# A change to a kernel

A Trainium2 kernel in Tile. Each change is traced through the code before it is run; then its result is given, and at the end why.

## The inputs

From the reference program:

~~~python
kernel_name = 'mk_adj_preln_d2_adj_256_6af9d3'
~~~

The reference program's inputs, by name, type and shape:

~~~text
x: float32 [128, 128, 256]
adj: float32 [128, 128, 128]
L0_gnn_weight: float32 [256, 256]
L0_gnn_bias: float32 [256]
L1_gnn_fc_w: float32 [256, 2048]
L1_gnn_fc_b: float32 [2048]
L1_gnn_q_w: float32 [256, 1]
L1_gnn_q_b: float32 [1]
L1_gnn_k_w: float32 [256, 1]
L1_gnn_k_b: float32 [1]
L1_gnn_fp_w: float32 [2048, 256]
L1_gnn_fp_b: float32 [256]
~~~

## The kernel

This version passes the check below.

~~~python
from contextlib import ExitStack
import concourse.bass as bass
import concourse.tile as tile
from concourse import mybir
from concourse.bass import ts
from concourse.masks import make_identity
from concourse._compat import with_exitstack
FP = mybir.dt.float32
AF = mybir.ActivationFunctionType
ALU = mybir.AluOpType
AX = mybir.AxisListType
PSUM = bass.MemoryType.PSUM
P = 128
D = 256
NC = D // P
H = 8
HD = H * D
GB = 4
Q = 32
NB = P // Q
NEG = -1000000000.0
EPS = 1e-5
@with_exitstack
def gnn_then_gat_kernel(
    ctx: ExitStack,
    tc: tile.TileContext,
    x: bass.AP,
    adj: bass.AP,
    w0: bass.AP,
    b0: bass.AP,
    fc_w: bass.AP,
    fc_b: bass.AP,
    q_w: bass.AP,
    q_b: bass.AP,
    k_w: bass.AP,
    k_b: bass.AP,
    fp_w: bass.AP,
    fp_b: bass.AP,
    out: bass.AP,
):
    nc = tc.nc
    NG = x.shape[0] // GB
    const = ctx.enter_context(tc.tile_pool(name="const", bufs=1))
    io = ctx.enter_context(tc.tile_pool(name="io", bufs=2))
    ident = const.tile([P, P], FP, name="ident")
    make_identity(nc, ident)
    eps = const.tile([P, 1], FP, name="eps")
    nc.vector.memset(eps, EPS)
    gp = ctx.enter_context(tc.tile_pool(name="group", bufs=2))
    at = ctx.enter_context(tc.tile_pool(name="attention", bufs=2))
    small = ctx.enter_context(tc.tile_pool(name="small", bufs=3))
    ps_m = ctx.enter_context(tc.tile_pool(name="ps_m", bufs=6, space=PSUM))
    ps_o = ctx.enter_context(tc.tile_pool(name="ps_o", bufs=1, space=PSUM))
    def load(g):
        xg = io.tile([P, GB, D], FP, name="xg", tag="xg")
        nc.sync.dma_start(xg, x[ts(g, GB)].rearrange("b n d -> n b d"))
        ag = io.tile([P, GB, P], FP, name="ag", tag="ag")
        nc.sync.dma_start(ag, adj[ts(g, GB)].rearrange("b n m -> n b m"))
        return xg, ag
    first = load(0)
    w0_sb = const.tile([P, NC, D], FP, name="w0_sb")
    nc.sync.dma_start(w0_sb, w0.rearrange("(c p) o -> p c o", p=P))
    b0_bc = const.tile([P, D], FP, name="b0_bc")
    nc.sync.dma_start(b0_bc, b0.partition_broadcast(P))
    fpb_bc = const.tile([P, D], FP, name="fpb_bc")
    wts = const.tile([P, 7, H, P], FP, name="wts")
    wt = [wts[:, m] for m in range(7)]
    wqk = const.tile([P, NC, Q], FP, name="wqk")
    nc.gpsimd.memset(wqk, 0.0)
    mq = const.tile([P, 1], FP, name="mq")
    mk = const.tile([P, 1], FP, name="mk")
    lb = const.tile([P, 1], FP, name="lb")
    rb = const.tile([P, 1], FP, name="rb")
    heads = const.tile([P, H], FP, name="heads")
    setup = ExitStack()
    sp = setup.enter_context(tc.tile_pool(name="setup", bufs=1))
    NK = HD // P
    ROWS = NK + 2 * NC
    rows_in = sp.tile([ROWS, P], FP, name="rows_in")
    nc.sync.dma_start(rows_in[0:NK], fc_b.rearrange("(k p) -> k p", p=P))
    nc.sync.dma_start(rows_in[NK : NK + NC], q_w.rearrange("(c p) o -> c (p o)", p=P))
    nc.sync.dma_start(rows_in[NK + NC : ROWS], k_w.rearrange("(c p) o -> c (p o)", p=P))
    fcw = sp.tile([P, NC, HD], FP, name="fcw")
    for c in range(NC):
        nc.sync.dma_start(fcw[:, c], fc_w[ts(c, P)])
    fpw = sp.tile([P, NK, D], FP, name="fpw")
    qkb = sp.tile([P, 2], FP, name="qkb")
    def more_loads():
        nc.sync.dma_start(fpw, fp_w.rearrange("(k p) o -> p k o", p=P))
        nc.sync.dma_start(qkb[:, 0:1], q_b.partition_broadcast(P))
        nc.sync.dma_start(qkb[:, 1:2], k_b.partition_broadcast(P))
        nc.sync.dma_start(fpb_bc, fp_b.partition_broadcast(P))
    fcwT = sp.tile([P, NK, D], FP, name="fcwT")
    cols = sp.tile([P, ROWS], FP, name="cols")
    ones = sp.tile([P, P], FP, name="ones")
    nc.gpsimd.memset(ones, 1.0)
    fcb_qk = sp.tile([P, NC, NB, Q], FP, name="fcb_qk")
    nc.gpsimd.memset(fcb_qk, 0.0)
    def setup_rows():
        cp = ps_m.tile([P, ROWS], FP, name="cp", tag="m")
        nc.tensor.transpose(cp, rows_in, ident[0:ROWS, 0:ROWS])
        nc.vector.tensor_copy(cols, cp)
        for two in range(2):
            for c in range(NC):
                nc.gpsimd.tensor_tensor(
                    fcb_qk[:, c, :, two * H : two * H + H],
                    cols[:, 0:NK].rearrange("p (h c) -> p c h", c=NC)[:, c]
                    .unsqueeze(1)
                    .to_broadcast([P, NB, H]),
                    cols[:, NK + two * NC + c : NK + two * NC + c + 1]
                    .unsqueeze(2)
                    .to_broadcast([P, NB, H]),
                    ALU.mult,
                )
        rows = sp.tile([P, Q], FP, name="rows")
        nc.vector.tensor_reduce(
            rows, ident.rearrange("p (g r) -> p r g", r=Q), AX.X, ALU.add
        )
        nc.vector.tensor_reduce(mq, rows[:, 0:H], AX.X, ALU.add)
        nc.vector.tensor_reduce(mk, rows[:, H : 2 * H], AX.X, ALU.add)
        nc.vector.tensor_tensor(heads, rows[:, 0:H], rows[:, H : 2 * H], ALU.add)
    def setup_turn(c):
        for k4 in range(NK // 4):
            tp = ps_m.tile([P, 4, P], FP, name="tp", tag="m")
            for kk in range(4):
                nc.tensor.transpose(tp[:, kk, :], fcw[:, c, ts(4 * k4 + kk, P)], ident)
            copy = nc.vector.tensor_copy if k4 % 2 else nc.scalar.copy
            copy(fcwT[:, ts(k4, 4), ts(c, P)], tp)
    def setup_wqk():
        qk_cols = cols[:, NK:ROWS].rearrange("p (two c) -> p c two", two=2)
        wp = ps_m.tile([P, NC, H, 2], FP, name="wp", tag="m")
        for h in range(H):
            for c in range(NC):
                for kk in range(NC):
                    nc.tensor.matmul(
                        wp[:, c, h, :],
                        lhsT=fcwT[:, NC * h + kk, ts(c, P)],
                        rhs=qk_cols[:, kk, :],
                        start=(kk == 0),
                        stop=(kk == NC - 1),
                    )
        nc.vector.tensor_copy(
            wqk[:, :, 0 : 2 * H].rearrange("p c (two h) -> p c two h", two=2),
            wp.rearrange("p c h two -> p c two h"),
        )
    def setup_weights(h, c):
        to = (slice(0, 5, 4), slice(1, 3))
        mp = ps_m.tile([P, D], FP, name="mp", tag="m")
        for kk in range(NC):
            nc.tensor.matmul(
                mp,
                lhsT=fcwT[:, NC * h + kk, ts(c, P)],
                rhs=fpw[:, NC * h + kk, :],
                start=(kk == 0),
                stop=(kk == NC - 1),
            )
        copy = nc.vector.tensor_copy if h % 2 else nc.scalar.copy
        copy(wts[:, to[c], h, :], mp.rearrange("p (o c) -> p o c", c=P))
    def setup_bias():
        bp = ps_m.tile([P, 1], FP, name="bp", tag="m")
        for kk in range(NC):
            nc.tensor.matmul(
                bp,
                lhsT=fcb_qk[:, kk].rearrange("p g r -> p (g r)"),
                rhs=ones[:, 0:1],
                start=(kk == 0),
                stop=(kk == NC - 1),
            )
        bias = sp.tile([P, 1], FP, name="bias")
        both = sp.tile([P, 1], FP, name="both")
        nc.vector.scalar_tensor_tensor(both, mq, qkb[:, 0:1], bp, ALU.mult, ALU.add)
        nc.vector.scalar_tensor_tensor(bias, mk, qkb[:, 1:2], both, ALU.mult, ALU.add)
        nc.vector.scalar_tensor_tensor(lb, bias, mq, mk, ALU.mult, ALU.add)
        nc.vector.scalar_tensor_tensor(rb, bias, mk, mq, ALU.mult, ALU.add)
    fb = sp.tile([P, D], FP, name="fb")
    def setup_fb(k):
        col = cols[:, k : k + 1]
        if k == 0:
            nc.vector.tensor_scalar(fb, fpw[:, k], col, None, ALU.mult)
        else:
            nc.vector.scalar_tensor_tensor(fb, fpw[:, k], col, fb, ALU.mult, ALU.add)
    def setup_fpb():
        bp = ps_m.tile([P, D], FP, name="fb_ps", tag="m")
        nc.tensor.matmul(bp, lhsT=ones, rhs=fb, start=True, stop=True)
        nc.vector.tensor_tensor(fpb_bc, bp, fpb_bc, ALU.add)
    def setup_sums(half):
        hs = ts(half, H // 2)
        nc.gpsimd.tensor_tensor(wt[6][:, hs], wt[2][:, hs], wt[4][:, hs], ALU.subtract)
        nc.vector.tensor_tensor(wt[4][:, hs], wt[4][:, hs], wt[0][:, hs], ALU.subtract)
        nc.vector.tensor_tensor(wt[5][:, hs], wt[2][:, hs], wt[4][:, hs], ALU.subtract)
        nc.gpsimd.tensor_tensor(wt[3][:, hs], wt[1][:, hs], wt[5][:, hs], ALU.subtract)
    def stats(s, key, src, b0):
        if b0 == 0:
            s[key] = small.tile([P, GB, 2], FP, name="mv", tag="mv")
        st = small.tile([P, 2, 6], FP, name="st", tag="st")
        for b in range(2):
            nc.vector.bn_stats(st[:, b, :], src[:, b0 + b, :])
            nc.vector.bn_aggr(s[key][:, b0 + b, :], st[:, b, :])
    def scale(s, key):
        rstd = small.tile([P, GB], FP, name="rstd", tag="rstd")
        nc.scalar.activation(rstd, s[key][:, :, 1], AF.Sqrt, bias=eps)
        nc.vector.reciprocal(rstd, rstd)
        nb = small.tile([P, GB], FP, name="nb", tag="nb")
        nc.vector.scalar_tensor_tensor(nb, s[key][:, :, 0], -1.0, rstd, ALU.mult, ALU.mult)
        s[key, "by"] = (rstd, nb)
    def apply(s, key, src, dst, b0):
        rstd, nb = s[key, "by"]
        for b in range(b0, b0 + 2):
            nc.scalar.activation(
                dst[:, b, :], src[:, b, :], AF.Relu,
                bias=nb[:, b : b + 1], scale=rstd[:, b : b + 1],
            )
    def begin(s):
        s["xg"], s["ag"] = load(s["g"]) if s["g"] else first
    def n1_stats(s, half):
        stats(s, "n1", s["xg"], 2 * half)
    def n1_scale(s):
        scale(s, "n1")
    def n1_apply(s, half):
        if half == 0:
            s["h"] = gp.tile([P, GB, D], FP, name="h", tag="h", bufs=1)
        apply(s, "n1", s["xg"], s["h"], 2 * half)
    def add_b0(s):
        nc.gpsimd.tensor_tensor(
            s["xg"], s["xg"], b0_bc.unsqueeze(1).to_broadcast([P, GB, D]), ALU.add
        )
    def make_mask(s):
        s["mask"] = gp.tile([P, GB, P], FP, name="mask", tag="mask")
        nc.gpsimd.tensor_scalar(s["mask"], s["ag"], -1.0, -NEG, ALU.add, ALU.mult)
    def turn_adj(s):
        tp = ps_m.tile([P, GB, P], FP, name="adj_ps", tag="m")
        for b in range(GB):
            nc.tensor.transpose(tp[:, b, :], s["ag"][:, b, :], ident)
        s["adjT"] = gp.tile([P, GB, P], FP, name="adjT", tag="adjT", bufs=1)
        nc.scalar.copy(s["adjT"], tp)
    def first_a(s, b2):
        if b2 == 0:
            s["ahT"] = gp.tile([P, GB, NC, P], FP, name="ahT", tag="ahT", bufs=1)
        pp = ps_m.tile([P, 2, NC, P], FP, name="ah_ps", tag="m")
        for bb in range(2):
            b = 2 * b2 + bb
            for c in range(NC):
                nc.tensor.matmul(
                    pp[:, bb, c, :],
                    lhsT=s["h"][:, b, ts(c, P)],
                    rhs=s["adjT"][:, b, :],
                    start=True,
                    stop=True,
                )
        nc.scalar.copy(s["ahT"][:, ts(b2, 2)], pp)
    def first_b(s, b2):
        if b2 == 0:
            s["x1"] = gp.tile([P, GB, D], FP, name="x1", tag="x1", bufs=4)
        op = ps_m.tile([P, 2, D], FP, name="x1_ps", tag="m")
        for bb in range(2):
            for c in range(NC):
                nc.tensor.matmul(
                    op[:, bb, :],
                    lhsT=s["ahT"][:, 2 * b2 + bb, c, :],
                    rhs=w0_sb[:, c, :],
                    start=(c == 0),
                    stop=(c == NC - 1),
                )
        nc.vector.tensor_tensor(
            s["x1"][:, ts(b2, 2), :], op, s["xg"][:, ts(b2, 2), :], ALU.add
        )
    def n2_stats(s, half):
        stats(s, "n2", s["x1"], 2 * half)
    def n2_scale(s):
        scale(s, "n2")
    def n2_apply(s, half):
        if half == 0:
            s["h2"] = gp.tile([P, GB, D], FP, name="h2", tag="h2", bufs=3)
        apply(s, "n2", s["x1"], s["h2"], 2 * half)
    def turn_h2(s, b2):
        if b2 == 0:
            s["h2T"] = gp.tile([P, GB, NC, P], FP, name="h2T", tag="h2T", bufs=1)
        tp = ps_m.tile([P, 2, NC, P], FP, name="h2T_ps", tag="m")
        for bb in range(2):
            for c in range(NC):
                nc.tensor.transpose(
                    tp[:, bb, c, :], s["h2"][:, 2 * b2 + bb, ts(c, P)], ident
                )
        nc.scalar.copy(s["h2T"][:, ts(b2, 2)], tp)
    def make_qk(s):
        qk = ps_m.tile([P, P], FP, name="qk_ps", tag="m")
        for b in range(GB):
            for c in range(NC):
                nc.tensor.matmul(
                    qk[ts(b, Q), :],
                    lhsT=wqk[:, c, :],
                    rhs=s["h2T"][:, b, c, :],
                    start=(c == 0),
                    stop=(c == NC - 1),
                )
        s["left"] = gp.tile([P, P], FP, name="left", tag="left")
        nc.vector.tensor_scalar(s["left"], qk, mq, lb, ALU.mult, ALU.add)
        kr = small.tile([P, P], FP, name="kr", tag="kr")
        nc.vector.tensor_scalar(kr, qk, mk, rb, ALU.mult, ALU.add)
        s["right"] = gp.tile([P, NB, H, Q], FP, name="right", tag="right", bufs=1)
        nc.gpsimd.tensor_tensor(
            s["right"],
            heads.unsqueeze(1).unsqueeze(3).to_broadcast([P, NB, H, Q]),
            kr.rearrange("p (j c) -> p j c", c=Q).unsqueeze(2).to_broadcast([P, NB, H, Q]),
            ALU.mult,
        )
    def logits(s, half, bs=range(GB)):
        js = ts(half, NB // 2)
        for b in bs:
            lp = ps_m.tile([P, NB // 2, H, Q], FP, name="logits", tag="m")
            s["l", half, b] = lp
            nc.tensor.matmul(
                lp,
                lhsT=s["left"][ts(b, Q), :],
                rhs=s["right"][ts(b, Q), js],
                start=True,
                stop=True,
            )
    def masked(s, half, bs=range(GB)):
        js = ts(half, NB // 2)
        for b in bs:
            if half == 0 and b % 2 == 0:
                s["a", b // 2] = at.tile([P, NB, 2, H, Q], FP, name="attn", tag="attn")
            nc.vector.tensor_tensor(
                s["a", b // 2][:, js, b % 2],
                s["l", half, b],
                s["mask"][:, b, :]
                .rearrange("p (j c) -> p j c", c=Q)[:, js]
                .unsqueeze(2)
                .to_broadcast([P, NB // 2, H, Q]),
                ALU.add,
            )
    def head_max(s, b):
        a = s["a", b // 2][:, :, b % 2]
        nc.vector.scalar_tensor_tensor(a, a, 0.01, a, ALU.mult, ALU.max)
        nmax = s["nmax", b] = small.tile([P, H], FP, name="nmax", tag="nmax", bufs=4)
        nc.vector.tensor_reduce(
            nmax, a.rearrange("p j h c -> p h j c"), AX.XY, ALU.max, negate=True
        )
        s["total", b] = small.tile([P, H], FP, name="total", tag="total", bufs=4)
    def exps(s, b, h0, nh):
        a = s["a", b // 2][:, :, b % 2]
        for h in range(h0, h0 + nh):
            nc.scalar.activation(
                a[:, :, h, :], a[:, :, h, :], AF.Exp,
                bias=s["nmax", b][:, h : h + 1], accum_out=s["total", b][:, h : h + 1],
            )
    def normal(s, b):
        a = s["a", b // 2][:, :, b % 2]
        total = s["total", b]
        nc.vector.reciprocal(total, total)
        nc.gpsimd.tensor_tensor(
            a, a, total.unsqueeze(1).unsqueeze(3).to_broadcast([P, NB, H, Q]), ALU.mult
        )
    def move(s, pair, queues=(nc.sync,)):
        ab = at.tile([P, NB, 2, H, Q], FP, name="attnB", tag="attnB")
        for i in range(NB):
            for j in range(NB):
                queues[(i + j) % len(queues)].dma_start(
                    ab[ts(j, Q), i], s["a", pair][ts(i, Q), j]
                )
        s["ab", pair] = ab
    def turn(s, b):
        aT = s["aT", b] = pool["un"].tile([P, H, P], FP, name="attnT", tag="attnT", bufs=4)
        nc.vector.transpose(
            aT.rearrange("p h (i r) -> p i h r", r=Q), s["ab", b // 2][:, :, b % 2]
        )
    HU = H // 2
    def aggregate(u, b, c):
        s, pair, half = u["s"], u["pair"], u["half"]
        u["g", b, c] = ps_m.tile([P, HU, P], FP, name="g_ps", tag="m")
        nc.tensor.matmul(
            u["g", b, c],
            lhsT=s["h2"][:, 2 * pair + b, ts(c, P)],
            rhs=s["aT", 2 * pair + b][:, ts(half, HU), :],
            start=True,
            stop=True,
        )
    def take(u, b, c):
        g, f = u["g", b, c], u["f"]
        def new(m):
            f[m] = pool["un"].tile([P, HU, P], FP, name=f"f{m}", tag=f"f{m}")
            return f[m]
        if (b, c) == (0, 0):
            nc.scalar.copy(new(0), g)
        elif (b, c) == (1, 1):
            nc.scalar.copy(new(3), g)
        elif (b, c) == (1, 0):
            nc.vector.tensor_tensor(new(4), g, f[3], ALU.add)
            nc.vector.tensor_tensor(new(6), f[0], g, ALU.subtract)
            nc.gpsimd.tensor_tensor(new(5), f[4], f[0], ALU.subtract)
        else:
            nc.scalar.copy(new(1), g)
            nc.gpsimd.tensor_tensor(new(2), f[1], f[5], ALU.subtract)
    SLOT = [(0, 0), (0, 3), (1, 2), (0, 1), (0, 2), (1, 0), (1, 1)]
    ORDER = [("g", 0, 0), 3, 0, ("g", 1, 1), 1, 4, ("g", 1, 0), 6, 5, ("g", 0, 1), 2]
    FIRST = (3, 6)
    LAST = (4, 2)
    def multiply(u, m):
        half = u["half"]
        bank, slot = SLOT[m]
        if half == 0 and m in FIRST:
            u["s"]["acc", u["pair"], bank] = ps_o.tile(
                [P, 4, P], FP, name=f"acc{bank}", tag=f"acc{bank}"
            )
        acc = u["s"]["acc", u["pair"], bank]
        for h in range(HU):
            nc.tensor.matmul(
                acc[:, slot, :],
                lhsT=u["f"][m][:, h, :],
                rhs=wt[m][:, half * HU + h, :],
                start=(half == 0 and h == 0 and m in FIRST),
                stop=(half == 1 and h == HU - 1 and m in LAST),
            )
    def combine(u, m):
        s, pair = u["s"], u["pair"]
        z = s["z"][:, ts(pair, 2), :].rearrange("p b (h o) -> p (b h) o", o=P)
        def add(o, a, b):
            nc.vector.tensor_tensor(o, a, b, ALU.add)
        def both(t):
            return t.unsqueeze(1).to_broadcast([P, 2, P])
        acc = s["acc", pair, m == 2]
        if m == 4:
            p1 = small.tile([P, P], FP, name="p1", tag="p1", bufs=2)
            w = s["w"] = small.tile([P, 2, P], FP, name="w", tag="w", bufs=2)
            nc.vector.tensor_copy(p1, acc[:, 0])
            add(w, acc[:, 1:3], both(p1))
            add(z[:, 0], acc[:, 3], p1)
        elif m == 2:
            w = s["w"]
            p6 = small.tile([P, P], FP, name="p6", tag="p6", bufs=2)
            v = small.tile([P, 2, P], FP, name="v", tag="v", bufs=2)
            nc.vector.tensor_copy(p6, acc[:, 0])
            add(v, acc[:, 1:3], both(p6))
            add(z[:, 2:4], w, both(v[:, 0]))
            add(z[:, 1], w[:, 1], v[:, 1])
    def residual_a(s, pair):
        js = ts(pair, 2)
        nc.gpsimd.tensor_tensor(
            s["h2"][:, js], s["h2"][:, js], fpb_bc.unsqueeze(1).to_broadcast([P, 2, D]), ALU.add
        )
    def residual_b(s, pair):
        js = ts(pair, 2)
        nc.gpsimd.tensor_tensor(s["z"][:, js], s["z"][:, js], s["h2"][:, js], ALU.add)
    def sigmoid(s, b0, nb):
        z = s["z"][:, b0 : b0 + nb]
        nc.scalar.activation(z, z, AF.Sigmoid)
    def finish(s, b0, nb):
        bs = slice(b0, b0 + nb)
        nc.gpsimd.tensor_tensor(s["z"][:, bs], s["z"][:, bs], s["x1"][:, bs], ALU.add)
        nc.sync.dma_start(
            out[GB * s["g"] + b0 : GB * s["g"] + b0 + nb].rearrange("b n d -> n b d"),
            s["z"][:, bs],
        )
    PLAN = [
        (0, "u", take, 0, 0, 0),
        (0, 1, logits, 0),
        (0, 1, masked, 0),
        (1, 2, add_b0),
        (3, "u", take, 0, 1, 1),
        (3, 1, logits, 1),
        (3, 1, masked, 1),
        (4, 2, make_mask),
        (6, 1, head_max, 0),
        (8, 2, turn_adj),
        (8, "u", take, 0, 1, 0),
        (9, "u", take, 0, 0, 1),
        (9, "u", combine, -1, 4),
        (9, 1, exps, 0, 0, 4),
        (10, 1, head_max, 1),
        (11, "u", take, 1, 0, 0),
        (11, "u", combine, -1, 2),
        (11, -1, residual_b, 1),
        (11, 1, exps, 0, 4, 4),
        (12, 1, normal, 0),
        (13, 2, first_a, 0),
        (13, 2, first_a, 1),
        (13, 1, exps, 1, 0, 1),
        (13, 1, head_max, 2),
        (14, "u", take, 1, 1, 1),
        (14, 1, exps, 1, 1, 3),
        (15, 1, exps, 1, 4, 4),
        (16, 0, turn, 3),
        (16, 2, first_b, 0),
        (17, 1, normal, 1),
        (17, "u", take, 1, 1, 0),
        (17, 1, exps, 2, 0, 4),
        (18, 2, first_b, 1),
        (18, 1, exps, 2, 4, 2),
        (18, 1, head_max, 3),
        (19, 2, n2_stats, 0),
        (20, "u", take, 1, 0, 1),
        (20, 1, exps, 2, 6, 2),
        (20, 1, move, 0),
        (21, 0, residual_a, 0),
        (21, 2, n2_stats, 1),
        (21, 1, exps, 3, 0, 2),
        (22, 1, normal, 2),
        (22, "u", take, 2, 0, 0),
        (23, 1, exps, 3, 2, 3),
        (24, 1, exps, 3, 5, 3),
        (25, "u", take, 2, 1, 1),
        (25, -1, sigmoid, 0, GB),
        (26, 2, n2_scale),
        (26, 3, n1_scale),
        (26, 1, normal, 3),
        (27, "u", combine, 1, 4),
        (27, 2, n2_apply, 0),
        (28, 2, n2_apply, 1),
        (28, "u", take, 2, 1, 0),
        (29, 3, n1_apply, 0),
        (29, 1, turn, 0),
        (30, 4, begin),
        (30, 1, move, 1),
        (31, "u", take, 2, 0, 1),
        (31, 1, turn, 1),
        (32, "u", combine, 1, 2),
        (32, 0, residual_b, 0),
        (33, 2, turn_h2, 0),
        (33, "u", take, 3, 0, 0),
        (33, 2, turn_h2, 1),
        (34, 3, n1_apply, 1),
        (34, -1, finish, 0, GB),
        (36, "u", take, 3, 1, 1),
        (37, 2, make_qk),
        (39, "u", take, 3, 1, 0),
        (39, 4, n1_stats, 0),
        (41, 4, n1_stats, 1),
        (42, "u", take, 3, 0, 1),
        (43, 1, turn, 2),
        (43, 0, residual_a, 1),
    ]
    groups = [{"g": g} for g in range(NG)]
    pool = {}
    ctx.enter_context(
        tc.manual_schedule(
            engines={
                mybir.EngineType.PE,
                mybir.EngineType.Activation,
                mybir.EngineType.DVE,
                mybir.EngineType.Pool,
                mybir.EngineType.SP,
            }
        )
    )
    s0, s1, s2, s3 = groups[:4]
    begin(s0)
    begin(s1)
    more_loads()
    for half in range(2):
        n1_stats(s0, half)
    n1_scale(s0)
    turn_adj(s0)
    for half in range(2):
        n1_apply(s0, half)
    setup_rows()
    first_a(s0, 0)
    first_a(s0, 1)
    add_b0(s0)
    make_mask(s0)
    first_b(s0, 0)
    first_b(s0, 1)
    setup_turn(0)
    for half in range(2):
        n2_stats(s0, half)
    n2_scale(s0)
    setup_turn(1)
    n2_apply(s0, 0)
    n2_apply(s0, 1)
    for half in range(2):
        n1_stats(s1, half)
    n1_scale(s1)
    setup_bias()
    setup_wqk()
    turn_h2(s0, 0)
    turn_h2(s0, 1)
    for half in range(2):
        n1_apply(s1, half)
    make_qk(s0)
    turn_adj(s1)
    for k in range(8):
        setup_fb(k)
    make_mask(s1)
    add_b0(s1)
    logits(s0, 0, (0, 1))
    logits(s0, 1, (0, 1))
    masked(s0, 0, (0, 1))
    masked(s0, 1, (0, 1))
    first_a(s1, 0)
    first_a(s1, 1)
    first_b(s1, 0)
    first_b(s1, 1)
    head_max(s0, 0)
    logits(s0, 0, (2, 3))
    exps(s0, 0, 0, H)
    head_max(s0, 1)
    logits(s0, 1, (2, 3))
    exps(s0, 1, 0, H)
    masked(s0, 0, (2, 3))
    masked(s0, 1, (2, 3))
    for half in range(2):
        n2_stats(s1, half)
    normal(s0, 0)
    n2_scale(s1)
    head_max(s0, 2)
    normal(s0, 1)
    move(s0, 0, (nc.sync, nc.scalar))
    begin(s2)
    begin(s3)
    for half in range(2):
        n2_apply(s1, half)
    for k in range(8, NK):
        setup_fb(k)
    for h in range(H):
        for c in range(NC):
            setup_weights(h, c)
    turn_h2(s1, 0)
    turn_h2(s1, 1)
    make_qk(s1)
    setup_fpb()
    head_max(s0, 3)
    exps(s0, 2, 0, H)
    exps(s0, 3, 0, H)
    setup_sums(0)
    setup_sums(1)
    setup.close()
    pool["un"] = ctx.enter_context(tc.tile_pool(name="unit", bufs=2))
    turn(s0, 0)
    turn(s0, 1)
    normal(s0, 2)
    normal(s0, 3)
    move(s0, 1)
    for half in range(2):
        n1_stats(s2, half)
    n1_scale(s2)
    for half in range(2):
        n1_apply(s2, half)
    turn(s0, 2)
    n1_stats(s3, 0)
    n1_stats(s3, 1)
    units = [None]
    for g in range(NG):
        cur = groups[g]
        cur["z"] = gp.tile([P, GB, D], FP, name="z", tag="z")
        last = units[-1]
        units = [{"s": cur, "pair": i // 2, "half": i % 2, "f": {}} for i in range(4)]
        for slot in range(4 * len(ORDER)):
            n, i = divmod(slot, len(ORDER))
            o = ORDER[i]
            if isinstance(o, tuple):
                aggregate(units[n], o[1], o[2])
            elif n or last:
                multiply(units[n - 1] if n else last, o)
            for at_, who, f, *args in PLAN:
                if at_ != slot:
                    continue
                if who == "u":
                    u = last if args[0] < 0 else units[args[0]]
                    if u:
                        f(u, *args[1:])
                elif g + who in range(NG):
                    f(groups[g + who], *args)
            if g == NG - 1 and slot == 33:
                sigmoid(cur, 0, 2)
            if g == NG - 1 and slot == 35:
                finish(cur, 0, 2)
    for o in ORDER:
        if not isinstance(o, tuple):
            multiply(units[3], o)
            combine(units[3], o)
    residual_b(cur, 1)
    sigmoid(cur, 2, 2)
    finish(cur, 2, 2)
_INS = [
    "x", "adj", "L0_gnn_weight", "L0_gnn_bias", "L1_gnn_fc_w", "L1_gnn_fc_b", "L1_gnn_q_w",
    "L1_gnn_q_b", "L1_gnn_k_w", "L1_gnn_k_b", "L1_gnn_fp_w", "L1_gnn_fp_b",
]
_OUTS = [((128, 128, 256), "float32")]
def kernel(**inputs):
    import numpy as _np
    import concourse.bacc as _bacc
    import concourse.tile as _tile
    from concourse import mybir as _mybir
    from concourse.bass_utils import run_bass_kernel_spmd as _run
    nc = _bacc.Bacc("TRN2", target_bir_lowering=False, num_devices=1)
    arrays, args = {}, []
    for name in _INS:
        a = _np.ascontiguousarray(inputs[name])
        arrays[f"in_{name}_dram"] = a
        args.append(nc.dram_tensor(f"in_{name}_dram", a.shape, _mybir.dt.from_np(a.dtype), kind="ExternalInput").ap())
    for i, (shape, dtype) in enumerate(_OUTS):
        dt = _mybir.dt.from_np(_np.dtype(dtype))
        args.append(nc.dram_tensor(f"out_{i}_dram", shape, dt, kind="ExternalOutput").ap())
    with _tile.TileContext(nc) as tc:
        gnn_then_gat_kernel(tc, *args)
    r = _run(nc, [arrays], core_ids=[0])
    got = tuple(r.results[0][f"out_{i}_dram"] for i in range(len(_OUTS)))
    return got[0]
~~~

## The check

Each version is built for the chip and then run in the instruction-level simulator with its race detector on. The run must end, and the outputs must be finite and agree with the reference within bounds. A version can fail by a data race, a semaphore race, a deadlock, NaN or inf, wrong values, a read of memory that it has not written, or a refusal by the build. The simulator fills memory that was never written with NaN and refuses most reads of bytes that still belong to an earlier tile. Tile gives a tile its slot at its first write; tiles of one tag take their slots in the order in which the code first writes them, while other ready work may be reordered; a deadlock over slots is found when the kernel is built.

## Change 1, to the kernel above

~~~diff
--- before.py
+++ after.py
@@ -126,24 +126,23 @@
                 nc.tensor.transpose(tp[:, kk, :], fcw[:, c, ts(4 * k4 + kk, P)], ident)
             copy = nc.vector.tensor_copy if k4 % 2 else nc.scalar.copy
             copy(fcwT[:, ts(k4, 4), ts(c, P)], tp)
-    def setup_wqk():
+    def setup_wqk(c):
         qk_cols = cols[:, NK:ROWS].rearrange("p (two c) -> p c two", two=2)
-        wp = ps_m.tile([P, NC, H, 2], FP, name="wp", tag="m")
+        wp = ps_m.tile([P, H, 2], FP, name="wp", tag="m")
         for h in range(H):
-            for c in range(NC):
-                for kk in range(NC):
-                    nc.tensor.matmul(
-                        wp[:, c, h, :],
-                        lhsT=fcwT[:, NC * h + kk, ts(c, P)],
-                        rhs=qk_cols[:, kk, :],
-                        start=(kk == 0),
-                        stop=(kk == NC - 1),
-                    )
+            for kk in range(NC):
+                nc.tensor.matmul(
+                    wp[:, h, :],
+                    lhsT=fcwT[:, NC * h + kk, ts(c, P)],
+                    rhs=qk_cols[:, kk, :],
+                    start=(kk == 0),
+                    stop=(kk == NC - 1),
+                )
         nc.vector.tensor_copy(
-            wqk[:, :, 0 : 2 * H].rearrange("p c (two h) -> p c two h", two=2),
-            wp.rearrange("p c h two -> p c two h"),
-        )
-    def setup_weights(h, c):
+            wqk[:, c, 0 : 2 * H].rearrange("p (two h) -> p two h", two=2),
+            wp.rearrange("p h two -> p two h"),
+        )
+    def setup_weights(h, c, on_dve):
         to = (slice(0, 5, 4), slice(1, 3))
         mp = ps_m.tile([P, D], FP, name="mp", tag="m")
         for kk in range(NC):
@@ -154,7 +153,7 @@
                 start=(kk == 0),
                 stop=(kk == NC - 1),
             )
-        copy = nc.vector.tensor_copy if h % 2 else nc.scalar.copy
+        copy = nc.vector.tensor_copy if on_dve else nc.scalar.copy
         copy(wts[:, to[c], h, :], mp.rearrange("p (o c) -> p o c", c=P))
     def setup_bias():
         bp = ps_m.tile([P, 1], FP, name="bp", tag="m")
@@ -172,16 +171,27 @@
         nc.vector.scalar_tensor_tensor(bias, mk, qkb[:, 1:2], both, ALU.mult, ALU.add)
         nc.vector.scalar_tensor_tensor(lb, bias, mq, mk, ALU.mult, ALU.add)
         nc.vector.scalar_tensor_tensor(rb, bias, mk, mq, ALU.mult, ALU.add)
+    NV = NK // 2
     fb = sp.tile([P, D], FP, name="fb")
+    fb2 = sp.tile([P, NK - NV, D], FP, name="fb2")
     def setup_fb(k):
         col = cols[:, k : k + 1]
         if k == 0:
             nc.vector.tensor_scalar(fb, fpw[:, k], col, None, ALU.mult)
         else:
             nc.vector.scalar_tensor_tensor(fb, fpw[:, k], col, fb, ALU.mult, ALU.add)
+    def setup_fb2():
+        n = NK - NV
+        nc.gpsimd.tensor_tensor(
+            fb2, fpw[:, NV:NK], cols[:, NV:NK].unsqueeze(2).to_broadcast([P, n, D]), ALU.mult
+        )
+        while n > 1:
+            n //= 2
+            nc.gpsimd.tensor_tensor(fb2[:, 0:n], fb2[:, 0:n], fb2[:, n : 2 * n], ALU.add)
     def setup_fpb():
         bp = ps_m.tile([P, D], FP, name="fb_ps", tag="m")
-        nc.tensor.matmul(bp, lhsT=ones, rhs=fb, start=True, stop=True)
+        nc.tensor.matmul(bp, lhsT=ones, rhs=fb, start=True, stop=False)
+        nc.tensor.matmul(bp, lhsT=ones, rhs=fb2[:, 0], start=False, stop=True)
         nc.vector.tensor_tensor(fpb_bc, bp, fpb_bc, ALU.add)
     def setup_sums(half):
         hs = ts(half, H // 2)
@@ -361,7 +371,7 @@
                 )
         s["ab", pair] = ab
     def turn(s, b):
-        aT = s["aT", b] = pool["un"].tile([P, H, P], FP, name="attnT", tag="attnT", bufs=4)
+        aT = s["aT", b] = at.tile([P, H, P], FP, name="attnT", tag="attnT", bufs=4)
         nc.vector.transpose(
             aT.rearrange("p h (i r) -> p i h r", r=Q), s["ab", b // 2][:, :, b % 2]
         )
@@ -571,15 +581,18 @@
         n1_stats(s1, half)
     n1_scale(s1)
     setup_bias()
-    setup_wqk()
+    begin(s2)
+    setup_fb2()
+    for k in range(NV):
+        setup_fb(k)
+    setup_wqk(0)
     turn_h2(s0, 0)
     turn_h2(s0, 1)
+    setup_wqk(1)
+    make_qk(s0)
     for half in range(2):
         n1_apply(s1, half)
-    make_qk(s0)
     turn_adj(s1)
-    for k in range(8):
-        setup_fb(k)
     make_mask(s1)
     add_b0(s1)
     logits(s0, 0, (0, 1))
@@ -588,53 +601,57 @@
     masked(s0, 1, (0, 1))
     first_a(s1, 0)
     first_a(s1, 1)
+    head_max(s0, 0)
+    exps(s0, 0, 0, H)
+    head_max(s0, 1)
     first_b(s1, 0)
     first_b(s1, 1)
-    head_max(s0, 0)
-    logits(s0, 0, (2, 3))
-    exps(s0, 0, 0, H)
-    head_max(s0, 1)
-    logits(s0, 1, (2, 3))
     exps(s0, 1, 0, H)
-    masked(s0, 0, (2, 3))
-    masked(s0, 1, (2, 3))
+    setup_weights(0, 0, True)
+    setup_weights(0, 1, True)
+    normal(s0, 0)
     for half in range(2):
         n2_stats(s1, half)
-    normal(s0, 0)
+    for half in range(2):
+        n1_stats(s2, half)
+    normal(s0, 1)
     n2_scale(s1)
-    head_max(s0, 2)
-    normal(s0, 1)
-    move(s0, 0, (nc.sync, nc.scalar))
-    begin(s2)
-    begin(s3)
+    n1_scale(s2)
     for half in range(2):
         n2_apply(s1, half)
-    for k in range(8, NK):
-        setup_fb(k)
-    for h in range(H):
-        for c in range(NC):
-            setup_weights(h, c)
+    for h in range(1, 3):
+        setup_weights(h, 0, True)
+        setup_weights(h, 1, True)
+    move(s0, 0, 3 * [nc.sync] + 2 * [nc.scalar])
+    setup_weights(3, 0, True)
+    setup_weights(3, 1, True)
     turn_h2(s1, 0)
     turn_h2(s1, 1)
     make_qk(s1)
+    logits(s0, 0, (2, 3))
+    masked(s0, 0, (2, 3))
+    logits(s0, 1, (2, 3))
+    masked(s0, 1, (2, 3))
+    for h in range(4, H):
+        setup_weights(h, 0, h == 4)
+        setup_weights(h, 1, False)
+    turn(s0, 0)
+    turn(s0, 1)
     setup_fpb()
-    head_max(s0, 3)
+    head_max(s0, 2)
     exps(s0, 2, 0, H)
-    exps(s0, 3, 0, H)
     setup_sums(0)
     setup_sums(1)
     setup.close()
     pool["un"] = ctx.enter_context(tc.tile_pool(name="unit", bufs=2))
-    turn(s0, 0)
-    turn(s0, 1)
+    head_max(s0, 3)
     normal(s0, 2)
+    for half in range(2):
+        n1_apply(s2, half)
+    exps(s0, 3, 0, H)
+    begin(s3)
     normal(s0, 3)
     move(s0, 1)
-    for half in range(2):
-        n1_stats(s2, half)
-    n1_scale(s2)
-    for half in range(2):
-        n1_apply(s2, half)
     turn(s0, 2)
     n1_stats(s3, 0)
     n1_stats(s3, 1)
~~~

### Trace

1. Hunks in order.
- `setup_wqk(c)`: one `[P, H, 2]` PSUM tile (tag "m") per c, filling `wqk[:, c, 0:16]`.
- `setup_weights(h, c, on_dve)`: the copy engine is chosen by argument.
- `NV = 8`, new `fb2` `[P, 8, D]` in pool "setup", new Pool-engine `setup_fb2`; `setup_fpb` becomes a two-matmul group.
- `turn`: `attnT`, 4 buffers, moves from pool "unit" (opened after `setup.close()`) to `at` (open from the start).
- Prologue reordering: `begin(s2)` earlier, `begin(s3)` later, logits of batches 2 and 3 after `make_qk(s1)`, `turn(s0, 0)` and `turn(s0, 1)` before `setup.close()`, `move(s0, 0)` over a five-entry queue list, `s2` statistics earlier.

2. `setup_wqk(c)`. For c=0, h=0 the matmuls are kk=0 with `start` and kk=1 with `stop`; h=1 opens only after h=0 has closed; h=7 is last. The Trainium skill's PSUM page says a later start clears bits over the bank but not data, and closed sums gain nothing more. `wqk` columns two*8+h receive `wp[:, h, two]`, as before. `fcwT` is complete after `setup_turn(1)`, `cols` after `setup_rows()`, and both calls precede `make_qk(s0)`. Closed.

3. `setup_fb2` and `setup_fpb`. n=8: multiply `fpw[:, 8:16]` by `cols[:, 8:16]`. n=4: slots 0..3 add 4..7; n=2: 0..1 add 2..3; n=1: 0 adds 1. `fb` takes k=0..7. The sum therefore covers all 16 terms once. The operands are SBUF float32, legal on GpSimd, and `fpw` is loaded by `more_loads()`. The two matmuls write the same `bp` with start True/False and stop False/True, so they accumulate. Closed.

4. `setup_weights` calls: h=0; then 1 and 2; then 3; then 4..7, each with c=0 and c=1. All 16 writes of `setup_weights` to `wts` come before `setup_sums`. Each `mp` is freed by its copy. Closed.

5. `begin(s2)`: tags `xg` and `ag` have two buffers, so s2 replaces s0. The readers of s0's `xg` end with `first_b(s0, 1)`, and those of its `ag` with `make_mask(s0)`, both earlier. `begin(s3)` replaces s1, whose last readers are `first_b(s1, 1)` and `make_mask(s1)`, also earlier. Statistics: `mv` has three buffers, and the sixth (s3) reuses that of n1 s1, already consumed. `h` has one buffer, and `n1_apply(s2)` follows `first_a(s1, 1)`. Closed.

6. Does `make_qk(s1)` deadlock? `right` has `bufs=1`, and `logits(s0, ·, (2, 3))` now stands after `make_qk(s1)`, which writes the next `right`.
The Pool write of s1's `right` must wait for PE to finish four logits of s0. On PE, `make_qk(s1)` needs `wqk` and `h2T`, not `right`; then the s0 logits run. They need PSUM slots freed by DVE: `left` (slot 2 of 2), `kr`, and then `masked(s0, ...)` into the second `attn` buffer. None of these waits on a Pool instruction behind the blocked write, since s0's mask and the two `normal` calls are earlier on Pool. With each engine keeping its own order there is no cycle. If the scheduler demanded one global order, the slot would never free; the page on the language gives separate engine queues, so this remains a lesser risk.

7. Prologue PSUM pressure: four logits tiles are open before `masked(s0, 1, (0, 1))`, then two `ah_ps`, making six of `bufs=6`. DVE runs the four masks before its later work, so slots return. `first_b` needs DVE after `head_max(s0, 1)`, which needs no later PE result. The later logits go two at a time with `masked` between. Closed.

8. `move(s0, 0, 3 * [nc.sync] + 2 * [nc.scalar])`: (i+j)%5 runs 0..4 and wraps at 5 and 6. All 16 blocks are issued once, after both `normal` calls. `turn(s0, 0)` and `turn(s0, 1)` follow and read `ab`. `attnT` first writes keep the order 0, 1, 2, then 3 at slot 16. Closed as ordering.

9. Space. While "setup" is open, is there room? Bytes per partition, with small tiles rounded to 32:
- const: ident 512, eps 32, w0 2048, b0 and fpb 2048, wts 28672, wqk 256, mq/mk/lb/rb/heads 160: 33728.
- io: xg 8192, ag 4096: 12288.
- group: h 4096, mask 4096, adjT 2048, ahT 4096, x1 16384, h2 12288, h2T 4096, left 1024, right 4096, z 8192: 60416.
- attention: attn 16384, attnB 16384, and now attnT 4 × 4096 = 16384: 49152.
- small: mv 96, st 192, rstd 96, nb 96, kr 1536, nmax and total 256, p1 1024, w 2048, p6 1024, v 2048: 8416.
- setup: rows_in 512, fcw, fpw and fcwT 49152, qkb 32, cols 96, ones 512, fcb_qk 1024, rows 128, bias and both 64, fb 1024, and now fb2 8192: 60736.
The sum is 224736.

10. The limit: the Trainium skill's SBUF page gives 224 KiB active less a 16 KiB descriptor scratch, about 208 KiB, or 212992 bytes. Before the change the sum was 224736 − 16384 − 8192 = 200160, which fits with 12832 to spare. The change adds 24576 and goes over by 11744.
Could anything shrink it? "setup" cannot share bytes with "attention", since both are open when `turn(s0, 0)` writes `attnT`. Pool "unit" is not counted, as it opens after `setup.close()`.
If bytes were claimed only at first write, z 8192 and p1, w, p6, v 6144 would not yet be held, leaving 210400, just under the limit. A pool with tags of `bufs` slots sized to the largest tile reads as a reservation over the pool's whole life, so that escape is doubtful. The finding stands: overflow under reservation.

11. Later lifetime: after `setup.close()`, "unit" holds 7 × 2 × 2048 = 28672 above 164000, total 192672, which fits. The overflow concerns only the setup period.

12. Weighing. The arithmetic, engine legality and buffer order of the new helpers close. The `right` slot in step 6 resolves with per-engine order. The space sum in steps 9 and 10 exceeds the usable SBUF by about 11.5 KiB, caused by moving `attnT` into `at` beside `fb2` while the setup pool is still open. It would be met at build, before anything runs. The forecast is a refusal for lack of space, with some doubt about how unused tags are reserved.

Verdict before the run: the build refuses it (chance of passing: 38 in 100).

### Result

The version was refused by the build.

~~~text
ValueError: Not enough space for pool "setup" with 59.3125 kb per partition, max_allocated=0 in MemoryType.SB. There was 47.6875 kb per partition left
  Pool allocated at kernel.py:76
  line 712, in kernel: gnn_then_gat_kernel(tc, *args)
~~~

## Trying a fix

Steps 9 and 10 found this: "setup" asks 59.3125 kb, step 9's 60736 bytes; 47.6875 kb is left beneath it, so 11904 bytes are lacking. `z`, `p1`, `w`, `p6` and `v`, unused until the main loop, reserve 14336 that "unit" can hold.

~~~diff
--- before.py
+++ after.py
@@ -432,6 +432,6 @@
         acc = s["acc", pair, m == 2]
         if m == 4:
-            p1 = small.tile([P, P], FP, name="p1", tag="p1", bufs=2)
-            w = s["w"] = small.tile([P, 2, P], FP, name="w", tag="w", bufs=2)
+            p1 = pool["un"].tile([P, P], FP, name="p1", tag="p1", bufs=2)
+            w = s["w"] = pool["un"].tile([P, 2, P], FP, name="w", tag="w", bufs=2)
             nc.vector.tensor_copy(p1, acc[:, 0])
             add(w, acc[:, 1:3], both(p1))
@@ -439,6 +439,6 @@
         elif m == 2:
             w = s["w"]
-            p6 = small.tile([P, P], FP, name="p6", tag="p6", bufs=2)
-            v = small.tile([P, 2, P], FP, name="v", tag="v", bufs=2)
+            p6 = pool["un"].tile([P, P], FP, name="p6", tag="p6", bufs=2)
+            v = pool["un"].tile([P, 2, P], FP, name="v", tag="v", bufs=2)
             nc.vector.tensor_copy(p6, acc[:, 0])
             add(v, acc[:, 1:3], both(p6))
@@ -659,5 +659,5 @@
     for g in range(NG):
         cur = groups[g]
-        cur["z"] = gp.tile([P, GB, D], FP, name="z", tag="z")
+        cur["z"] = pool["un"].tile([P, GB, D], FP, name="z", tag="z")
         last = units[-1]
         units = [{"s": cur, "pair": i // 2, "half": i % 2, "f": {}} for i in range(4)]
~~~

"setup" then finds 48832 + 14336 = 63168 bytes against 60736. After `setup.close()`, "unit" needs 28672 + 14336 = 43008 of the same 63168. Each moved tag keeps two buffers, and its first writes follow every setup reader in the code. The remaining risk is a fault hidden so far, chiefly the single `right` buffer of step 6, whose s0 readers now stand after `make_qk(s1)`; separate engine orders should resolve it. Chance of passing: 77 in 100.

The patched version passed the check.

The run confirms that the patched version builds and agrees with the reference; it was not run on a chip. The patch cures the overflow and keeps the whole change. The moved tiles may take bytes that setup tiles held; their first writes then wait for the last uses of those tiles. "whose s0 readers now stand after `make_qk(s1)`" holds only for batches 2 and 3. Returning `attnT` to "unit" would also need both early turns after `setup.close()`.

## Why change 1 failed

The build rule, as the message shows it, is that a pool takes all its slots, written or not, while it stays open. In the kernel before the change, `attnT` lay in "unit", opened after `setup.close()`, so its slots never stood beside those of "setup", and `fb2` did not exist. `fb2` alone would still have fitted; the four `attnT` slots alone would not.

On a chip. The build refuses this version, so no program exists and nothing reaches a chip.

The trace in hindsight. The forecast was right, and by the real cause, which steps 9 and 10 decided. Step 10 is false in two numbers. "goes over by 11744" is 11904, since 60736 − 48832 = 11904. "12832 to spare" is 12672, since 212832 − 200160 = 12672; 212832 is 164000 + 48832. The 160 bytes between the two limits are not in the printed code. The result settles step 10's doubt about bytes "claimed only at first write": 210400 would have fitted, yet the build refused. The patched version reaches that same total by reserving those tags later. Step 6 left a lesser risk over `right`; the patched version keeps that order and built and ran.

To carry over. When a change moves a tag into a pool that is open earlier, or adds a tile or a slot to any pool, add up in bytes every slot of all pools of that memory that are open together, counting tags not yet written.
